# A change to a kernel

A Trainium2 kernel in Tile. Each change is traced through the code before it is run; then its result is given, and at the end why.

## The inputs

From the reference program:

~~~python
kernel_name = 'mk_pixart_seq_d4_seqx_r4_32abc5'
~~~

The reference program's inputs, by name, type and shape:

~~~text
x: float32 [16, 256, 256]
cond_1024: float32 [16, 256]
ctx_1024: float32 [16, 77, 256]
mask_BxS2_bf1: bool [16, 77]
mask_SxS_bk0: bool [256, 256]
L0_xcond_adaLN_W: float32 [256, 2304]
L0_xcond_adaLN_b: float32 [2304]
L0_xcond_norm1_w: float32 [256]
L0_xcond_qkv_W: float32 [256, 768]
L0_xcond_attn_out_W: float32 [256, 256]
L0_xcond_normc_w: float32 [256]
L0_xcond_cq_W: float32 [256, 256]
L0_xcond_ck_W: float32 [256, 256]
L0_xcond_cv_W: float32 [256, 256]
L0_xcond_co_W: float32 [256, 256]
L0_xcond_norm2_w: float32 [256]
L0_xcond_mlp_W1: float32 [256, 1024]
L0_xcond_mlp_b1: float32 [1024]
L0_xcond_mlp_W2: float32 [1024, 256]
L0_xcond_mlp_b2: float32 [256]
L1_xcond_Wq: float32 [256, 256]
L1_xcond_bq: float32 [256]
L1_xcond_Wkv: float32 [256, 512]
L1_xcond_bkv: float32 [512]
L1_xcond_Wp: float32 [256, 256]
L1_xcond_bp: float32 [256]
L1_xcond_Wss_q: float32 [256, 512]
L1_xcond_bss_q: float32 [512]
L1_xcond_Wss_kv: float32 [256, 512]
L1_xcond_bss_kv: float32 [512]
L2_xcond_W_mod: float32 [256, 1536]
L2_xcond_b_mod: float32 [1536]
L2_xcond_W_qkv: float32 [256, 768]
L2_xcond_b_qkv: float32 [768]
L2_xcond_W_proj: float32 [256, 256]
L2_xcond_b_proj: float32 [256]
L2_xcond_W_qc: float32 [256, 256]
L2_xcond_b_qc: float32 [256]
L2_xcond_W_kvc: float32 [256, 512]
L2_xcond_b_kvc: float32 [512]
L2_xcond_W_cproj: float32 [256, 256]
L2_xcond_b_cproj: float32 [256]
L2_xcond_W_mlp1: float32 [256, 1024]
L2_xcond_b_mlp1: float32 [1024]
L2_xcond_W_mlp2: float32 [1024, 256]
L2_xcond_b_mlp2: float32 [256]
L3_xcond_ln1_w: float32 [512, 256]
L3_xcond_ln1_b: float32 [512]
L3_xcond_ln2_w: float32 [512, 256]
L3_xcond_ln2_b: float32 [512]
L3_xcond_ln3_w: float32 [512, 256]
L3_xcond_ln3_b: float32 [512]
L3_xcond_qkv_w: float32 [768, 256]
L3_xcond_sa_out_w: float32 [256, 256]
L3_xcond_q_w: float32 [256, 256]
L3_xcond_k_w: float32 [256, 256]
L3_xcond_v_w: float32 [256, 256]
L3_xcond_ca_out_w: float32 [256, 256]
L3_xcond_ffn_w1: float32 [1024, 256]
L3_xcond_ffn_b1: float32 [1024]
L3_xcond_ffn_w2: float32 [256, 1024]
L3_xcond_ffn_b2: float32 [256]
~~~

## The kernel

This version passes the check below.

~~~python
from contextlib import ExitStack
import numpy as np
import concourse.bass as bass
import concourse.tile as tile
from concourse import mybir
from concourse.masks import make_identity
from concourse._compat import with_exitstack
F32 = mybir.dt.float32
U8 = mybir.dt.uint8
AF = mybir.ActivationFunctionType
ALU = mybir.AluOpType
AX = mybir.AxisListType
B, N, D, H, HD, LC, FF = 16, 256, 256, 16, 16, 77, 1024
P = 128
NT = N // P
NC = D // P
NF = FF // P
CT = B * LC
FLT_MAX = float(np.finfo(np.float32).max)
SCALE = 0.25
TW = 128 * 4
BLOCKS = {
    "a": [("q", 256), ("qr", 256), ("k", 256), ("kr", 256), ("v", 256), ("o", 256),
          ("cq", 256), ("ck", 256), ("cv", 256), ("co", 256)],
    "b": [("w1", 1024), ("w2", 1024)],
    "c": [("xq", 256), ("xk", 256), ("xv", 256), ("xo", 256),
          ("q", 256), ("k", 256), ("v", 256), ("o", 256),
          ("cq", 256), ("ck", 256), ("cv", 256), ("co", 256)],
    "d": [("w1", 1024), ("w2", 1024)],
    "e": [("q", 256), ("qr", 256), ("k", 256), ("kr", 256), ("v", 256), ("o", 256),
          ("cq", 256), ("cqr", 256), ("ck", 256), ("ckr", 256), ("cv", 256), ("co", 256)],
    "f": [("w1", 1024), ("w2", 1024)],
}
WMAX = 2 * 256 * 12
VECS = [("head", 8),
        ("m0a", 4), ("m0x", 4), ("m0m", 4), ("m1q", 4), ("m1k", 4),
        ("m2a", 4), ("m2m", 4), ("m3a", 4), ("m3x", 4), ("m3m", 4),
        ("n0a", 2), ("n0x", 2), ("n0m", 2),
        ("b1_0", 8), ("b1_2", 8), ("b1_3", 8),
        ("bq1", 2), ("bk1", 2), ("bq2", 2), ("bk2", 2), ("bqc2", 2), ("bkc2", 2)]
VOFF, _o = {}, 0
for _n, _c in VECS:
    VOFF[_n] = _o
    _o += _c
NV = _o
ROWS = ["g0a", "g0x", "g0m", "g2a", "g2m", "mlp0", "p1", "p2", "cp2", "mlp2", "mlp3", "v1", "v2", "vc2"]
ROW = {n: i for i, n in enumerate(ROWS)}
GATES = {"g0a": 0, "g0x": 1, "g0m": 2, "g2a": 3, "g2m": 4}
@with_exitstack
def pixart_kernel(ctx: ExitStack, tc: tile.TileContext, x, cond_t, ctx_in, mask_c, mask_s, tables, vecs, rows,
                  mod0, mod1, mod2, mod3, wa, wb, wc, wd, we, wf, out):
    nc = tc.nc
    PSUM = bass.MemoryType.PSUM
    BF16 = mybir.dt.bfloat16
    BIG = float(2.0 ** 120)
    const = ctx.enter_context(tc.tile_pool(name="const", bufs=1))
    wpool = ctx.enter_context(tc.tile_pool(name="weights", bufs=1))
    cpool = ctx.enter_context(tc.tile_pool(name="ctxT", bufs=2))
    work = ctx.enter_context(tc.tile_pool(name="work", bufs=2))
    small = ctx.enter_context(tc.tile_pool(name="small", bufs=4))
    ps_s = ctx.enter_context(tc.tile_pool(name="ps_s", bufs=2, space=PSUM))
    ps_e = ctx.enter_context(tc.tile_pool(name="ps_e", bufs=2, space=PSUM))
    ps_v = ctx.enter_context(tc.tile_pool(name="ps_v", bufs=1, space=PSUM))
    ps_m = ctx.enter_context(tc.tile_pool(name="ps_m", bufs=2, space=PSUM))
    ident = const.tile([P, P], F32, name="ident")
    make_identity(nc, ident)
    identb = const.tile([P, P], BF16, name="identb")
    nc.vector.tensor_copy(identb, ident)
    nhalf = const.tile([P, NT], F32, name="nhalf")
    nc.gpsimd.memset(nhalf, -0.5)
    onesb = const.tile([P, P], BF16, name="onesb")
    nc.gpsimd.memset(onesb, 1.0)
    condT = const.tile([P, NC, B], F32, name="condT")
    nc.sync.dma_start(condT, cond_t)
    vec = const.tile([P, NV], F32, name="vec")
    nc.sync.dma_start(vec, vecs)
    row = const.tile([B, D], F32, name="row")
    nc.sync.dma_start(row, rows)
    x_sb = const.tile([P, B, NT, D], F32, name="x_sb")
    mb = const.tile([P, NT, N], BF16, name="mb")
    mbT = const.tile([P, NT, N], BF16, name="mbT")
    kbm = const.tile([P, B, LC], BF16, name="kbm")
    kbT = const.tile([P, B], F32, name="kbT")
    tab = const.tile([P, 4, N], F32, name="tab")
    cos_k, sin_k, cos_q, sin_q = (tab[:, i, :] for i in range(4))
    scondT = const.tile([P, NC, B], F32, name="scondT")
    grow = const.tile([B, len(GATES), D], F32, name="grow")
    def vcol(name, i=0):
        return vec[:, VOFF[name] + i:VOFF[name] + i + 1]
    def pick(j, n):
        return ident[0:B, j:j + 1].to_broadcast([B, n])
    ident_x = ident.rearrange("p (r x) -> p x r", x=32)
    par = const.tile([P, 2], F32, name="par")
    spot = const.tile([P, 2], F32, name="spot")
    for p in range(2):
        nc.vector.tensor_reduce(par[:, p:p + 1], ident_x[:, HD * p:HD * p + HD, :], AX.XY, ALU.add)
        nc.vector.tensor_reduce(spot[:, p:p + 1], ident_x[:, HD * (1 - p), :], AX.X, ALU.add)
    open_ = const.tile([P, 2], F32, name="open_")
    nc.vector.tensor_scalar(open_, spot, -1.0, 1.0, ALU.mult, ALU.add)
    openq = const.tile([P, 2], F32, name="openq")
    nc.vector.tensor_scalar_mul(openq, open_, SCALE)
    hot = const.tile([P, 4, 32], F32, name="hot")
    nc.gpsimd.memset(hot, 0.0)
    for j in range(4):
        nc.gpsimd.memset(hot[:, j, j:j + 1], 1.0)
    mxs = []
    for j in range(3):
        m = const.tile([P, NT, 2, P], F32, name=f"mxt{j}")
        nc.gpsimd.memset(m, 0.0)
        mxs.append(m)
    qbias, kbias = {}, {}
    for n in ("bq1", "bq2", "bqc2"):
        t = const.tile([P, 2, NC], F32, name=f"qb_{n}")
        for p in range(2):
            nc.vector.tensor_scalar(t[:, p, :], vec[:, VOFF[n]:VOFF[n] + NC], openq[:, p:p + 1], None, ALU.mult)
        qbias[n] = t
    for n in ("bk1", "bk2", "bkc2"):
        t = const.tile([P, 2, NC], F32, name=f"kb_{n}")
        for p in range(2):
            nc.vector.tensor_scalar(t[:, p, :], vec[:, VOFF[n]:VOFF[n] + NC], par[:, p:p + 1], spot[:, p:p + 1],
                                    ALU.mult, ALU.add)
        kbias[n] = t
    def load_weights(src, block):
        tag = "wm" if len(BLOCKS[block]) == 2 else "wa"
        w = wpool.tile([P, 2 * 2048 if tag == "wm" else WMAX], F32, tag=tag, name=f"w_{block}")
        nc.sync.dma_start(w[:, 0:src.shape[1]], src)
        views, off = {}, 0
        for name, cols in BLOCKS[block]:
            if name == "w2":
                views[name] = w[:, off:off + NF * D].rearrange("p (c n) -> p c n", n=D)
                off += NF * D
            else:
                views[name] = w[:, off:off + NC * cols].rearrange("p (c n) -> p c n", n=cols)
                off += NC * cols
        return views
    mods = {}
    def modulation(name, src, col, width, shift_at, scale_at, c_t, bias, norm=None, gate=None):
        w = work.tile([P, NC, 768], F32, tag="wmod", bufs=1, name=f"wmod_{name}")
        nc.sync.dma_start(w[:, :, 0:width], src[:, :, col:col + width])
        ps = ps_m.tile([P, TW], F32, tag="m", name=f"psmod_{name}")
        ps4 = ps[:, 0:4 * B].rearrange("p (s b) -> p s b", b=B)
        for s, at in enumerate((shift_at, scale_at)):
            for c in range(NC):
                for k in range(NC):
                    nc.tensor.matmul(ps4[:, 2 * s + c, :], lhsT=w[:, k, at + c * P:at + (c + 1) * P], rhs=c_t[:, k, :],
                                     start=(k == 0), stop=(k == NC - 1))
        m = const.tile([P, 4, B], F32, name=f"mod_{name}")
        v = vec[:, VOFF[bias]:VOFF[bias] + 4].unsqueeze(2).to_broadcast([P, 4, B])
        nc.vector.tensor_tensor(m, ps4, v, ALU.add)
        if norm is None:
            nc.vector.tensor_scalar_add(m[:, 2:4, :], m[:, 2:4, :], 1.0)
        else:
            for c in range(NC):
                nc.vector.tensor_scalar(m[:, 2 + c, :], m[:, 2 + c, :], 1.0, vcol(norm, c), ALU.add, ALU.mult)
        mods[name] = m
        if gate is not None:
            pg = ps_m.tile([P, TW], F32, tag="m", name=f"psgate_{name}")
            nc.tensor.matmul(pg[0:B, 0:D], lhsT=pick(ROW[gate], B), rhs=row, start=True, stop=False)
            for k in range(NC):
                nc.tensor.matmul(pg[0:B, 0:D], lhsT=c_t[:, k, :], rhs=w[:, k, 512:768], start=False, stop=(k == NC - 1))
            nc.vector.tensor_copy(grow[:, GATES[gate], :], pg[0:B, 0:D])
    def norm_stats(src, parts, n, eps_list, name):
        st = small.tile([P, n, 6], F32, tag="st", name=f"st_{name}")
        mv = small.tile([P, n, 2], F32, tag="mv", name=f"mv_{name}")
        for t in range(n):
            nc.vector.bn_stats(st[0:parts, t, :], src[0:parts, t, :])
            nc.vector.bn_aggr(mv[0:parts, t, :], st[0:parts, t, :])
        rstds = []
        for i, eps in enumerate(eps_list):
            r = small.tile([P, n], F32, tag=f"rstd{i}", name=f"rstd{i}_{name}")
            nc.gpsimd.tensor_scalar_add(r[0:parts], mv[0:parts, :, 1], eps)
            nc.gpsimd.tensor_tensor(r[0:parts], r[0:parts], nhalf[0:parts, 0:n], ALU.pow)
            rstds.append(r)
        return mv, rstds
    def norm_steps(s, b, eps, mod, name):
        def stats():
            s["mv"], (s["rstd"],) = norm_stats(x_sb[:, b], P, NT, [eps], name)
        def scale():
            xn = work.tile([P, NT, D], F32, tag="xn", name=f"xn_{name}")
            for t in range(NT):
                nc.vector.tensor_scalar(xn[:, t, :], x_sb[:, b, t, :], s["mv"][:, t, 0:1], s["rstd"][:, t:t + 1],
                                        ALU.subtract, ALU.mult)
            s["xn"] = xn
        def turn():
            pt = ps_m.tile([P, NC, N], F32, tag="m", name=f"pt_{name}")
            for c in range(NC):
                for t in range(NT):
                    nc.tensor.transpose(pt[:, c, t * P:(t + 1) * P], s["xn"][:, t, c * P:(c + 1) * P], ident)
            xT = work.tile([P, NC, N], F32, tag="xT", name=f"xT_{name}")
            if mod is None:
                nc.scalar.copy(xT, pt)
            else:
                for c in range(NC):
                    nc.scalar.activation(xT[:, c, :], pt[:, c, :], AF.Identity,
                                         scale=mod[:, 2 + c, b:b + 1], bias=mod[:, c, b:b + 1])
            s["xT"] = xT
        return [stats, scale, turn]
    def context_T(names, epss):
        tiles = [cpool.tile([P, NC, CT], F32, tag="ctxT", name=f"ctxT_{n}") for n in names]
        for j in range(0, CT, P):
            rows_n = min(P, CT - j)
            c_in = work.tile([P, 1, D], F32, tag="cin", name=f"cin_{names[0]}_{j}")
            nc.sync.dma_start(c_in[0:rows_n, 0, :], ctx_in[j:j + rows_n, :])
            normed = [e for e in epss if e is not None]
            if normed:
                mv, rstds = norm_stats(c_in, rows_n, 1, normed, f"c{names[0]}_{j}")
            for i, eps in enumerate(epss):
                if eps is None:
                    src = c_in
                else:
                    src = work.tile([P, 1, D], F32, tag="cn", name=f"cn_{names[i]}_{j}")
                    nc.vector.tensor_scalar(src[0:rows_n, 0, :], c_in[0:rows_n, 0, :], mv[0:rows_n, 0, 0:1],
                                            rstds[normed.index(eps)][0:rows_n, 0:1], ALU.subtract, ALU.mult)
                pt = ps_m.tile([P, TW], F32, tag="m", name=f"ptc_{names[i]}_{j}")
                pt3 = pt[:, 0:NC * P].rearrange("p (c q) -> p c q", c=NC)
                for c in range(NC):
                    nc.tensor.transpose(pt3[:, c, 0:rows_n], src[0:rows_n, 0, c * P:(c + 1) * P],
                                        ident[0:rows_n, 0:rows_n])
                nc.scalar.copy(tiles[i][:, :, j:j + rows_n], pt3[:, :, 0:rows_n])
        return tiles
    def project_T(dst, w, xT, n):
        for g in range(NC):
            for k in range(NC):
                nc.tensor.matmul(dst[:, g, :], lhsT=w[:, k, g * P:(g + 1) * P], rhs=xT[:, k, :],
                                 start=(k == 0), stop=(k == NC - 1))
    def turned_part(w, xT, n, half, table, tag, name):
        ps = ps_m.tile([P, TW], F32, tag="m", name=f"ps{tag}_{name}")
        p3 = ps[:, 0:NC * n].rearrange("p (c n) -> p c n", n=n)
        project_T(p3, w, xT, n)
        reps = NC * (n // half)
        t = work.tile([P, reps, half], F32, tag=f"rope{tag}", bufs=1, name=f"r{tag}_{name}")
        nc.vector.tensor_tensor(t, ps[:, 0:NC * n].rearrange("p (u n) -> p u n", n=half),
                                table[:, 0:half].unsqueeze(1).to_broadcast([P, reps, half]), ALU.mult)
        return t.rearrange("p u n -> p (u n)")
    def query_steps(s, w, wr, bias, half, name):
        def new():
            s["qS"] = work.tile([P, NC, 2, N], F32, tag="qS", name=f"qS_{name}")
            return s["qS"]
        def plain():
            qS = new()
            ps = ps_m.tile([P, NC, N], F32, tag="m", name=f"psq_{name}")
            project_T(ps, w, s["xT"], N)
            if bias is None:
                for p in range(2):
                    nc.scalar.activation(qS[:, :, p, :], ps, AF.Copy, scale=openq[:, p:p + 1])
            else:
                for g in range(NC):
                    for p in range(2):
                        nc.scalar.activation(qS[:, g, p, :], ps[:, g, :], AF.Identity, scale=openq[:, p:p + 1],
                                             bias=qbias[bias][:, p, g:g + 1])
        def part1():
            s["r1"] = turned_part(w, s["xT"], N, half, cos_q, "1", f"q{name}")
        def part2():
            r2 = turned_part(wr, s["xT"], N, half, sin_q, "2", f"q{name}")
            q1 = work.tile([P, NC, N], F32, tag="q1", name=f"q1_{name}")
            nc.gpsimd.tensor_add(q1.rearrange("p c n -> p (c n)"), s["r1"], r2)
            qS = new()
            for p in range(2):
                nc.vector.tensor_scalar(qS[:, :, p, :], q1, open_[:, p:p + 1], None, ALU.mult)
        return [plain] if wr is None else [part1, part2]
    def key_steps(s, w, wr, src, n, bias, half, name):
        def plain():
            ps = ps_m.tile([P, TW], F32, tag="m", name=f"psk_{name}")
            p3 = ps[:, 0:NC * n].rearrange("p (c n) -> p c n", n=n)
            project_T(p3, w, src(), n)
            kz = s["kz"] = work.tile([P, NC, 2, n], F32, tag="kz", name=f"kz_{name}")
            if bias is None:
                for p in range(2):
                    nc.scalar.activation(kz[:, :, p, :], p3, AF.Identity, scale=par[:, p:p + 1],
                                         bias=spot[:, p:p + 1])
            else:
                for g in range(NC):
                    for p in range(2):
                        nc.scalar.activation(kz[:, g, p, :], p3[:, g, :], AF.Identity, scale=par[:, p:p + 1],
                                             bias=kbias[bias][:, p, g:g + 1])
        def part1():
            s["r1"] = turned_part(w, src(), n, half, cos_k, "1", f"k{name}")
        def part2():
            r2 = turned_part(wr, src(), n, half, sin_k, "2", f"k{name}")
            k1 = work.tile([P, NC, n], F32, tag="q1", name=f"k1_{name}")
            nc.gpsimd.tensor_add(k1.rearrange("p c n -> p (c n)"), s["r1"], r2)
            kz = s["kz"] = work.tile([P, NC, 2, n], F32, tag="kz", name=f"kz_{name}")
            for p in range(2):
                nc.vector.tensor_scalar(kz[:, :, p, :], k1, par[:, p:p + 1], spot[:, p:p + 1], ALU.mult, ALU.add)
        return [plain] if wr is None else [part1, part2]
    def value_steps(s, w, src, n, bias, name):
        def plain():
            nk = (n + P - 1) // P
            rows_n = min(n, P)
            v = work.tile([P, nk, H // 2, 3, HD], F32, tag="v", name=f"v_{name}")
            vf = v[0:rows_n].rearrange("p t h z w -> p (t h) z w")
            nc.gpsimd.memset(vf[:, :, 1, :], 0.0)
            ps = ps_m.tile([P, TW], F32, tag="m", name=f"psv_{name}")
            xT = src()
            for t in range(nk):
                o = ps[0:rows_n, t * D:(t + 1) * D]
                if bias is not None:
                    nc.tensor.matmul(o, lhsT=pick(ROW[bias], rows_n), rhs=row, start=True, stop=False)
                for k in range(NC):
                    nc.tensor.matmul(o, lhsT=xT[:, k, t * P:t * P + rows_n], rhs=w[:, k, :],
                                     start=(k == 0 and bias is None), stop=(k == NC - 1))
            nc.scalar.copy(vf[:, :, 0:3:2, :],
                           ps[0:rows_n, 0:nk * D].rearrange("p (h z w) -> p h z w", z=2, w=HD))
            s["v"] = v.rearrange("p t h z w -> p t h (z w)")
        return [plain]
    def residual_steps(s, b, lhsT, w, nk, bias, gate, name, parts=1):
        def part(i):
            if i == 0:
                s["po"] = ps_m.tile([P, NT, D], F32, tag="m", name=f"po_{name}")
            seq = [(t, k) for t in range(NT) for k in range(nk)]
            n = len(seq) // parts
            for t, k in seq[i * n:(i + 1) * n]:
                if k == 0 and bias is not None:
                    nc.tensor.matmul(s["po"][:, t, :], lhsT=pick(ROW[bias], P), rhs=row, start=True, stop=False)
                nc.tensor.matmul(s["po"][:, t, :], lhsT=lhsT(k, t), rhs=w[:, k, :],
                                 start=(k == 0 and bias is None), stop=(k == nk - 1))
        def gate_row():
            pg = ps_m.tile([P, TW], F32, tag="m", name=f"pg_{name}")
            nc.tensor.matmul(pg[:, 0:D], lhsT=pick(b, P), rhs=grow[:, GATES[gate], :], start=True, stop=True)
            s["gb"] = work.tile([P, 1, D], F32, tag="gb", name=f"gb_{name}")
            nc.scalar.copy(s["gb"][:, 0, :], pg[:, 0:D])
        def add():
            if gate is None:
                nc.vector.tensor_tensor(x_sb[:, b], x_sb[:, b], s["po"], ALU.add)
                return
            tmp = work.tile([P, NT, D], F32, tag="tmp", bufs=1, name=f"tmp_{name}")
            nc.vector.tensor_tensor(tmp, s["po"], s["gb"].to_broadcast([P, NT, D]), ALU.mult)
            nc.gpsimd.tensor_add(x_sb[:, b].rearrange("p t d -> p (t d)"), x_sb[:, b].rearrange("p t d -> p (t d)"),
                                 tmp.rearrange("p t d -> p (t d)"))
        steps = [(lambda i=i: part(i)) for i in range(parts)] + [add]
        return steps if gate is None else [gate_row] + steps
    def max_step(s, g, t, r, masked, name):
        def run():
            ps = ps_s.tile([P, 2, N], F32, tag="s", name=f"s_{name}")
            R = slice(32 * r, 32 * r + 32)
            if masked:
                nc.tensor.matmul(ps, lhsT=identb, rhs=mb[:, t, :].unsqueeze(1).to_broadcast([P, 2, N]),
                                 start=True, stop=False)
            for p in range(2):
                nc.tensor.matmul(ps[:, p, :], lhsT=s["qS"][R, g, p, t * P:(t + 1) * P], rhs=s["kz"][R, g, p, :],
                                 start=not masked, stop=not masked or p == 1)
            m = s["mx", g].rearrange("q t p c -> q t (p c)")
            at = HD + 32 * r
            nc.vector.tensor_reduce(m[:, t, at:at + P - HD + 1:P - HD], ps, AX.X, ALU.max, negate=True)
        return run
    def max_step_cross(s, g, r, b, masked, name):
        def run():
            full = ps_s.tile([P, TW], F32, tag="s", name=f"s_{name}")
            ps = full[:, 0:4 * LC].rearrange("p (u k) -> p u k", k=LC)
            R = slice(32 * r, 32 * r + 32)
            if masked:
                nc.tensor.matmul(ps, lhsT=onesb[32 * r:32 * r + 1, :],
                                 rhs=kbm[32 * r:32 * r + 1, b, :].unsqueeze(1).to_broadcast([1, 4, LC]),
                                 start=True, stop=False)
            for t in range(NT):
                for p in range(2):
                    nc.tensor.matmul(ps[:, 2 * t + p, :], lhsT=s["qS"][R, g, p, t * P:(t + 1) * P],
                                     rhs=s["kz"][R, g, p, :], start=not masked,
                                     stop=not masked or (t == NT - 1 and p == 1))
            m = s["mx", g].rearrange("q t p c -> q t (p c)")
            at = HD + 32 * r
            nc.vector.tensor_reduce(m[:, :, at:at + P - HD + 1:P - HD],
                                    ps.rearrange("q (t p) k -> q t p k", p=2), AX.X, ALU.max, negate=True)
        return run
    turn_no = [0]
    def max_begin(s, g):
        def run():
            s["mx", g] = mxs[turn_no[0] % len(mxs)]
            turn_no[0] += 1
        return run
    def max_turn(s, g, name):
        def run():
            pt = ps_m.tile([P, 2, N], F32, tag="m", name=f"mt_{name}")
            for p in range(2):
                for t in range(NT):
                    nc.tensor.transpose(pt[:, p, t * P:(t + 1) * P], s["mx", g][:, t, p, :], ident)
            qx = s["qx", g] = work.tile([P, 2, N], F32, tag="qx", bufs=3, name=f"qx_{name}")
            nc.vector.tensor_tensor(qx, s["qS"][:, g], pt, ALU.add)
        return run
    def exp_step(s, g, kc, r, n, masked, b, name):
        def run():
            ps = ps_e.tile([P, 2, N], F32, tag="e", name=f"se_{name}")
            R = slice(32 * r, 32 * r + 32)
            rows_n = min(n, P)
            whole = masked and n == N
            if whole:
                nc.tensor.matmul(ps, lhsT=identb, rhs=mbT[:, kc, :].unsqueeze(1).to_broadcast([P, 2, N]),
                                 start=True, stop=False)
            for p in range(2):
                nc.tensor.matmul(ps[0:rows_n, p, :], lhsT=s["kz"][R, g, p, kc * P:kc * P + rows_n],
                                 rhs=s["qx", g][R, p, :], start=not whole, stop=not whole or p == 1)
            e = s["e", g, kc, r] = work.tile([P, 2, N], F32, tag="e", bufs=9, name=f"e_{name}")
            if masked and n != N:
                nc.scalar.activation(e[0:rows_n], ps[0:rows_n], AF.Exp, bias=kbT[0:rows_n, b:b + 1])
            else:
                nc.scalar.activation(e[0:rows_n], ps[0:rows_n], AF.Exp)
        return run
    def weigh_step(s, g, kc, n, name):
        def run():
            nk = (n + P - 1) // P
            rows_n = min(n, P)
            if g == 0 and kc == 0:
                s["av"] = ps_v.tile([P, NC, N], F32, tag="av", name=f"av_{name}")
                s["sm"] = ps_v.tile([P, N], F32, tag="sm", name=f"sm_{name}")
            for p in range(2):
                for r in range(4):
                    nc.tensor.matmul(s["av"][32 * r:32 * r + 32, g, :],
                                     lhsT=s["v"][0:rows_n, kc, 4 * g + r, HD * p:HD * p + 32],
                                     rhs=s["e", g, kc, r][0:rows_n, p, :],
                                     start=(p == 0 and kc == 0), stop=(p == 1 and kc == nk - 1))
                for r in range(4):
                    nc.tensor.matmul(s["sm"][32 * r:32 * r + 32, :], lhsT=hot[0:rows_n, 2 * g + p, :],
                                     rhs=s["e", g, kc, r][0:rows_n, p, :],
                                     start=(g == 0 and p == 0 and kc == 0),
                                     stop=(g == NC - 1 and p == 1 and kc == nk - 1))
        return run
    def divide_steps(s, name):
        def take():
            s["avs"] = work.tile([P, NC, N], F32, tag="avs", bufs=1, name=f"avs_{name}")
            nc.scalar.copy(s["avs"], s["av"])
            s["sms"] = work.tile([P, N], F32, tag="sms", bufs=1, name=f"sms_{name}")
            nc.scalar.copy(s["sms"], s["sm"])
        def turn():
            pt = ps_m.tile([P, NT, P], F32, tag="m", name=f"st_{name}")
            for t in range(NT):
                nc.tensor.transpose(pt[:, t, :], s["sms"][:, t * P:(t + 1) * P], ident)
            rec = s["rec"] = small.tile([P, NT, NC, 8], F32, tag="rec", bufs=2, name=f"rec_{name}")
            for t in range(NT):
                nc.vector.reciprocal(rec[:, t].rearrange("q g (r p) -> q r g p", p=2),
                                     pt[:, t, :].rearrange("q (r x) -> q r x", x=32)[:, :, 0:4]
                                     .rearrange("q r (g p) -> q r g p", p=2))
            s["rx"] = work.tile([P, NT, NC, P], F32, tag="rx", bufs=1, name=f"rx_{name}")
            nc.vector.tensor_copy(s["rx"].rearrange("q t g (h w) -> q (t g h) w", w=HD),
                                  rec.rearrange("q t g h -> q (t g h)").unsqueeze(2)
                                  .to_broadcast([P, NT * NC * 8, HD]))
        def spread():
            pr = ps_m.tile([P, NC, N], F32, tag="m", name=f"pr_{name}")
            for g in range(NC):
                for t in range(NT):
                    nc.tensor.transpose(pr[:, g, t * P:(t + 1) * P],
                                        s["rx"][:, t, g, :], ident)
            s["oT"] = work.tile([P, NC, N], F32, tag="oT", name=f"oT_{name}")
            nc.vector.tensor_tensor(s["oT"], s["avs"], pr, ALU.mult)
        return [take, turn, spread]
    events = []
    lane = [0.0]
    def at(time, step):
        events.append((time, len(events), step))
    def emit():
        for _, _, step in sorted(events, key=lambda e: e[:2]):
            step()
        events.clear()
        lane[0] = 0.0
    class Block:
        def __init__(self, b, name, n, pre, w_o, bias_o, gate, masked=False):
            self.b, self.name, self.n, self.pre_of = b, name, n, pre
            self.w_o, self.bias_o, self.gate, self.masked = w_o, bias_o, gate, masked
            self.units = 8 if n == N else 4
            self.s = {}
        def place(self, t0, before):
            s, n, g_len = self.s, self.n, self.units
            nk = (n + P - 1) // P
            pre = self.pre_of(s, f"{self.name}{self.b}")
            for i, f in enumerate(pre):
                at(t0 - before + (i + 0.5) * before / (len(pre) + 1), f)
            for g in range(NC):
                tg = t0 + g * g_len
                at(tg - 0.5, max_begin(s, g))
                for j in range(g_len):
                    nm = f"{self.name}{self.b}_{g}{j}"
                    if n == N:
                        at(tg + j, max_step(s, g, j // 4, j % 4, self.masked, nm))
                    else:
                        at(tg + j, max_step_cross(s, g, j, self.b, self.masked, nm))
                te = tg + g_len
                at(te + 1.2, max_turn(s, g, f"{self.name}{self.b}_{g}"))
                te = lane[0] = max(te + 2.3, lane[0])
                for j in range(g_len):
                    at(te + j, exp_step(s, g, j // 4, j % 4, n, self.masked, self.b, f"{self.name}{self.b}_{g}{j}"))
                for kc in range(nk):
                    at(te + 4 * kc + 4.5, weigh_step(s, g, kc, n, f"{self.name}{self.b}"))
                lane[0] += g_len
            end = lane[0] + 1.2
            nm = f"{self.name}{self.b}"
            post = divide_steps(s, nm) + residual_steps(
                s, self.b, lambda k, t: s["oT"][:, k, t * P:(t + 1) * P], self.w_o, NC, self.bias_o, self.gate, nm)
            for i, f in enumerate(post):
                at(end + 1.4 * i, f)
            return end + 1.4 * len(post)
    def run_attention(kinds):
        done = {}
        nxt = [0] * len(kinds)
        t, last = 12.0, 12.0
        while any(i < B for i in nxt):
            best = None
            for j in range(len(kinds)):
                b = nxt[j]
                if b == B or (j and b >= nxt[j - 1]):
                    continue
                ready = done.get((j - 1, b), -1e9) + last
                if best is None or max(ready, t) < best[0] - 1e-6 or (max(ready, t) <= best[0] + 1e-6 and j > best[1]):
                    best = (max(ready, t), j)
            t0, j = best
            b = nxt[j]
            nxt[j] += 1
            blk = kinds[j](b)
            done[j, b] = blk.place(t0, last)
            last = 2.0 * blk.units
            t = t0 + last
        emit()
    def self_kind(w, eps, mod, half, biases, masked, gate, bias_o, name):
        bq, bk, bv = biases
        def make(b):
            def pre(s, nm):
                return (norm_steps(s, b, eps, mod, nm) + query_steps(s, w["q"], w.get("qr"), bq, half, nm)
                        + key_steps(s, w["k"], w.get("kr"), lambda: s["xT"], N, bk, half, nm)
                        + value_steps(s, w["v"], lambda: s["xT"], N, bv, nm))
            return Block(b, name, N, pre, w["o"], bias_o, gate, masked)
        return make
    def cross_kind(w, p_, eps, mod, rotary, ctxT, biases, masked, gate, bias_o, name):
        bq, bk, bv = biases
        def make(b):
            cT = ctxT[:, :, b * LC:(b + 1) * LC]
            def pre(s, nm):
                return (norm_steps(s, b, eps, mod, nm)
                        + key_steps(s, w[p_ + "k"], w[p_ + "kr"] if rotary else None, lambda: cT, LC, bk, LC, nm)
                        + value_steps(s, w[p_ + "v"], lambda: cT, LC, bv, nm)
                        + query_steps(s, w[p_ + "q"], w[p_ + "qr"] if rotary else None, bq, N, nm))
            return Block(b, name, LC, pre, w[p_ + "o"], bias_o, gate, masked)
        return make
    def run_mlp(w, eps, mod, func, b1, b2, gate, name, after=None):
        pools = ((ps_s, "s"), (ps_e, "e"))
        for b in range(B):
            s, nm, t0 = {}, f"{name}{b}", 12.0 * b
            for i, f in enumerate(norm_steps(s, b, eps, mod, nm)):
                at(t0 - 11 + 3 * i, f)
            hs = {}
            def hidden(i, s=s, hs=hs, nm=nm):
                pool, tag = pools[i % 2]
                ph = pool.tile([P, 2, N], F32, tag=tag, name=f"ph_{nm}_{i}")
                h = hs[i] = work.tile([P, 2, N], F32, tag="e", bufs=9, name=f"h_{nm}_{i}")
                for j in range(2):
                    f = 2 * i + j
                    for k in range(NC):
                        nc.tensor.matmul(ph[:, j, :], lhsT=w["w1"][:, k, f * P:(f + 1) * P], rhs=s["xT"][:, k, :],
                                         start=(k == 0), stop=(k == NC - 1))
                    nc.scalar.activation(h[:, j, :], ph[:, j, :], func, bias=vcol(b1, f))
            for i in range(4):
                at(t0 + 2 * i, lambda i=i, hidden=hidden: hidden(i))
            post = residual_steps(s, b, lambda k, t, hs=hs: hs[k // 2][:, k % 2, t * P:(t + 1) * P], w["w2"], NF,
                                  b2, gate, nm, parts=2)
            for i, f in enumerate(post):
                at(t0 + 8.5 + 2 * i, f)
            if after is not None:
                at(t0 + 8.5 + 2 * len(post), lambda b=b: after(b))
        emit()
    modulation("0a", mod0, 0, 768, 0, 256, condT, "m0a", norm="n0a", gate="g0a")
    for b in range(2):
        nc.sync.dma_start(x_sb[:, b], x[b].rearrange("(t p) d -> p t d", p=P))
    w = load_weights(wa, "a")
    nc.sync.dma_start(tab, tables)
    m8 = work.tile([P, NT, N], U8, tag="m8", bufs=1, name="m8")
    nc.sync.dma_start(m8, mask_s.rearrange("(t p) k -> p t k", p=P))
    mf = work.tile([P, NT, N], F32, tag="xn", name="mf")
    nc.vector.tensor_scalar(mf, m8, -1.0, BIG, ALU.add, ALU.mult)
    nc.vector.tensor_copy(mb, mf)
    pmt = ps_m.tile([P, NT, N], F32, tag="m", name="pmt")
    for c in range(NT):
        for t in range(NT):
            nc.tensor.transpose(pmt[:, c, t * P:(t + 1) * P], mf[:, t, c * P:(c + 1) * P], ident)
    nc.vector.tensor_copy(mbT, pmt)
    c8 = work.tile([P, B, LC], U8, tag="c8", bufs=1, name="c8")
    nc.sync.dma_start(c8.rearrange("p b k -> p (b k)"), mask_c.partition_broadcast(P))
    nc.vector.tensor_scalar(kbm, c8, -1.0, BIG, ALU.add, ALU.mult)
    pkb = ps_m.tile([P, TW], F32, tag="m", name="pkb")
    for b in range(B):
        nc.tensor.matmul(pkb[0:LC, b:b + 1], lhsT=kbm[0:1, b, :], rhs=onesb[0:1, 0:1], start=True, stop=True)
    nc.vector.tensor_copy(kbT[0:LC], pkb[0:LC, 0:B])
    for b in range(2, B):
        nc.sync.dma_start(x_sb[:, b], x[b].rearrange("(t p) d -> p t d", p=P))
    modulation("0x", mod0, 768, 768, 0, 256, condT, "m0x", norm="n0x", gate="g0x")
    (ctxT,) = context_T(["0"], [None])
    nob = (None, None, None)
    run_attention([
        self_kind(w, 1e-5, mods["0a"], P, nob, True, "g0a", None, "a"),
        cross_kind(w, "c", 1e-5, mods["0x"], False, ctxT, nob, True, "g0x", None, "ac"),
    ])
    modulation("0m", mod0, 1536, 768, 0, 256, condT, "m0m", norm="n0m", gate="g0m")
    w = load_weights(wb, "b")
    run_mlp(w, 1e-5, mods["0m"], AF.Gelu_apprx_tanh, "b1_0", "mlp0", "g0m", "b")
    nc.scalar.activation(scondT, condT, AF.Silu)
    modulation("1q", mod1, 0, 512, 256, 0, scondT, "m1q")
    modulation("1k", mod1, 512, 512, 256, 0, scondT, "m1k")
    modulation("2a", mod2, 0, 768, 0, 256, scondT, "m2a", gate="g2a")
    modulation("2m", mod2, 768, 768, 0, 256, scondT, "m2m", gate="g2m")
    w = load_weights(wc, "c")
    ctx1, ctx2 = context_T(["1", "2"], [1e-5, 1e-6])
    for c in range(NC):
        c3 = ctx1[:, c, :].rearrange("p (b k) -> p b k", k=LC)
        nc.vector.tensor_tensor(c3, c3, mods["1k"][:, 2 + c, :].unsqueeze(2).to_broadcast([P, B, LC]), ALU.mult)
        nc.vector.tensor_tensor(c3, c3, mods["1k"][:, c, :].unsqueeze(2).to_broadcast([P, B, LC]), ALU.add)
    run_attention([
        cross_kind(w, "x", 1e-5, mods["1q"], False, ctx1, ("bq1", "bk1", "v1"), False, None, "p1", "cx"),
        self_kind(w, 1e-6, mods["2a"], None, ("bq2", "bk2", "v2"), False, "g2a", "p2", "c"),
        cross_kind(w, "c", 1e-6, None, False, ctx2, ("bqc2", "bkc2", "vc2"), False, None, "cp2", "cc"),
    ])
    w = load_weights(wd, "d")
    run_mlp(w, 1e-6, mods["2m"], AF.Gelu_apprx_tanh, "b1_2", "mlp2", "g2m", "d")
    modulation("3a", mod3, 0, 512, 256, 0, condT, "m3a")
    modulation("3x", mod3, 512, 512, 256, 0, condT, "m3x")
    modulation("3m", mod3, 1024, 512, 256, 0, condT, "m3m")
    w = load_weights(we, "e")
    (ctxT,) = context_T(["3"], [None])
    run_attention([
        self_kind(w, 1e-5, mods["3a"], N, nob, False, None, None, "e"),
        cross_kind(w, "c", 1e-5, mods["3x"], True, ctxT, nob, False, None, None, "ec"),
    ])
    w = load_weights(wf, "f")
    run_mlp(w, 1e-5, mods["3m"], AF.Gelu, "b1_3", "mlp3", None, "f",
            after=lambda b: nc.sync.dma_start(out[b].rearrange("(t p) d -> p t d", p=P), x_sb[:, b]))
def _lay_out(i):
    f = {k: np.asarray(v) for k, v in i.items()}
    def kn(w):
        k, n = w.shape
        return np.ascontiguousarray(w.reshape(k // P, P, n).transpose(1, 0, 2))
    def flat(*ws):
        return np.concatenate([kn(w).reshape(P, -1) for w in ws], axis=1)
    turned = np.arange(D) ^ 8
    def cols(v):
        return v.reshape(-1, P).T
    L0, L1, L2, L3 = ({k[len(p):]: v for k, v in f.items() if k.startswith(p)}
                      for p in ("L0_xcond_", "L1_xcond_", "L2_xcond_", "L3_xcond_"))
    def thirds(w):
        return [w[:, j * D:(j + 1) * D] for j in range(w.shape[1] // D)]
    q0, k0, v0 = thirds(L0["qkv_W"])
    k1, v1 = thirds(L1["Wkv"])
    q2, k2, v2 = thirds(L2["W_qkv"])
    kc2, vc2 = thirds(L2["W_kvc"])
    q3, k3, v3 = thirds(L3["qkv_w"].T)
    cq3, ck3 = L3["q_w"].T, L3["k_w"].T
    b0, b2 = L0["adaLN_b"].reshape(9, D), L2["b_mod"].reshape(6, D)
    s1q, s1k = L1["bss_q"].reshape(2, D), L1["bss_kv"].reshape(2, D)
    s3 = [L3[f"ln{j}_b"].reshape(2, D) for j in (1, 2, 3)]
    bqkv2, bkv1, bkvc2 = L2["b_qkv"].reshape(3, D), L1["bkv"].reshape(2, D), L2["b_kvc"].reshape(2, D)
    v = {
        "head": np.eye(8, dtype=np.float32).repeat(HD, axis=1),
        "m0a": b0[0:2], "m0x": b0[3:5], "m0m": b0[6:8], "m1q": s1q[::-1], "m1k": s1k[::-1],
        "m2a": b2[0:2], "m2m": b2[3:5], "m3a": s3[0][::-1], "m3x": s3[1][::-1], "m3m": s3[2][::-1],
        "n0a": L0["norm1_w"], "n0x": L0["normc_w"], "n0m": L0["norm2_w"],
        "b1_0": L0["mlp_b1"], "b1_2": L2["b_mlp1"], "b1_3": L3["ffn_b1"],
        "bq1": L1["bq"], "bk1": bkv1[0], "bq2": bqkv2[0], "bk2": bqkv2[1], "bqc2": L2["b_qc"], "bkc2": bkvc2[0],
    }
    r = {
        "g0a": b0[2], "g0x": b0[5], "g0m": b0[8], "g2a": b2[2], "g2m": b2[5],
        "mlp0": L0["mlp_b2"], "p1": L1["bp"], "p2": L2["b_proj"], "cp2": L2["b_cproj"], "mlp2": L2["b_mlp2"],
        "mlp3": L3["ffn_b2"], "v1": bkv1[1], "v2": bqkv2[2], "vc2": bkvc2[1],
    }
    rows = np.zeros((B, D), np.float32)
    for n, j in ROW.items():
        rows[j] = r[n]
    inv_freq = (1.0 / np.float32(10000.0) ** (np.arange(0, HD, 2, dtype=np.float32) / HD)).astype(np.float32)
    ang = np.outer(inv_freq[np.arange(P) % 8], np.arange(N, dtype=np.float32)).astype(np.float32)
    sign = np.where(np.arange(P) % HD < 8, -1.0, 1.0).astype(np.float32)[:, None]
    cos, sin = np.cos(ang), np.sin(ang) * sign
    tables = np.stack([cos, sin, cos * np.float32(SCALE), sin * np.float32(SCALE)], axis=1).astype(np.float32)
    return {
        "x": f["x"],
        "cond_t": kn(f["cond_1024"].T),
        "ctx_in": f["ctx_1024"].reshape(CT, D),
        "mask_c": f["mask_BxS2_bf1"].reshape(CT),
        "mask_s": f["mask_SxS_bk0"],
        "tables": tables,
        "vecs": np.concatenate([cols(np.ascontiguousarray(v[n])) for n, _ in VECS], axis=1),
        "rows": rows,
        "mod0": kn(L0["adaLN_W"]),
        "mod1": kn(np.concatenate([L1["Wss_q"], L1["Wss_kv"]], axis=1)),
        "mod2": kn(L2["W_mod"]),
        "mod3": kn(np.concatenate([L3[f"ln{j}_w"].T for j in (1, 2, 3)], axis=1)),
        "wa": flat(q0, q0[:, turned], k0, k0[:, turned], v0, L0["attn_out_W"],
                   L0["cq_W"], L0["ck_W"], L0["cv_W"], L0["co_W"]),
        "wb": flat(L0["mlp_W1"], L0["mlp_W2"]),
        "wc": flat(L1["Wq"], k1, v1, L1["Wp"], q2, k2, v2, L2["W_proj"], L2["W_qc"], kc2, vc2, L2["W_cproj"]),
        "wd": flat(L2["W_mlp1"], L2["W_mlp2"]),
        "we": flat(q3, q3[:, turned], k3, k3[:, turned], v3, L3["sa_out_w"].T,
                   cq3, cq3[:, turned], ck3, ck3[:, turned], L3["v_w"].T, L3["ca_out_w"].T),
        "wf": flat(L3["ffn_w1"].T, L3["ffn_w2"].T),
    }
def kernel(**inputs):
    import concourse.bacc as _bacc
    import concourse.tile as _tile
    from concourse.bass_utils import run_bass_kernel_spmd as _run
    nc = _bacc.Bacc("TRN2", target_bir_lowering=False, num_devices=1)
    arrays, args = {}, []
    for name, a in _lay_out(inputs).items():
        a = np.ascontiguousarray(a)
        arrays[f"in_{name}_dram"] = a
        args.append(nc.dram_tensor(f"in_{name}_dram", a.shape, mybir.dt.from_np(a.dtype), kind="ExternalInput").ap())
    args.append(nc.dram_tensor("out_0_dram", (B, N, D), F32, kind="ExternalOutput").ap())
    with _tile.TileContext(nc) as tc:
        pixart_kernel(tc, *args)
    r = _run(nc, [arrays], core_ids=[0])
    return r.results[0]["out_0_dram"]
~~~

## The check

Each version is built for the chip and then run in the instruction-level simulator with its race detector on. The run must end, and the outputs must be finite and agree with the reference within bounds. A version can fail by a data race, a semaphore race, a deadlock, NaN or inf, wrong values, a read of memory that it has not written, or a refusal by the build. The simulator fills memory that was never written with NaN and refuses most reads of bytes that still belong to an earlier tile. Tile gives a tile its slot at its first write; tiles of one tag take their slots in the order in which the code first writes them, while other ready work may be reordered; a deadlock over slots is found when the kernel is built. The race detector takes semaphore waits and drains, with what follows from them, as order. Queue order serves between TensorE's matmuls and transposes, except in the row-tile case below; on another engine it does not order a compute instruction's write after an earlier compute instruction's read, whatever the distance. It also counts as data races, when nothing orders them, two engines on one PSUM bank and 32-partition quadrant, reads included; two matmuls from different row tiles of one tiling mode into one bank and quadrant; and two Pool instructions in which different Q7 cores both read or both write the same 16 partitions, the cores being counted from each operand's start partition. A wait on an engine's compute instruction covers its earlier compute instructions. Most reads of SBUF or PSUM bytes last written under another tensor's name are refused, padding included.

## Change 1, to the kernel above

~~~diff
--- before.py
+++ after.py
@@ -50,6 +50,7 @@
 def pixart_kernel(ctx: ExitStack, tc: tile.TileContext, x, cond_t, ctx_in, mask_c, mask_s, tables, vecs, rows,
                   mod0, mod1, mod2, mod3, wa, wb, wc, wd, we, wf, out):
     nc = tc.nc
+    ctx.enter_context(tc.manual_schedule())
     PSUM = bass.MemoryType.PSUM
     BF16 = mybir.dt.bfloat16
     BIG = float(2.0 ** 120)
@@ -104,7 +105,7 @@
     for j in range(4):
         nc.gpsimd.memset(hot[:, j, j:j + 1], 1.0)
     mxs = []
-    for j in range(3):
+    for j in range(2):
         m = const.tile([P, NT, 2, P], F32, name=f"mxt{j}")
         nc.gpsimd.memset(m, 0.0)
         mxs.append(m)
@@ -199,7 +200,7 @@
         tiles = [cpool.tile([P, NC, CT], F32, tag="ctxT", name=f"ctxT_{n}") for n in names]
         for j in range(0, CT, P):
             rows_n = min(P, CT - j)
-            c_in = work.tile([P, 1, D], F32, tag="cin", name=f"cin_{names[0]}_{j}")
+            c_in = work.tile([P, 1, D], F32, tag="gb", name=f"cin_{names[0]}_{j}")
             nc.sync.dma_start(c_in[0:rows_n, 0, :], ctx_in[j:j + rows_n, :])
             normed = [e for e in epss if e is not None]
             if normed:
@@ -208,7 +209,7 @@
                 if eps is None:
                     src = c_in
                 else:
-                    src = work.tile([P, 1, D], F32, tag="cn", name=f"cn_{names[i]}_{j}")
+                    src = work.tile([P, 1, D], F32, tag="sms", bufs=1, name=f"cn_{names[i]}_{j}")
                     nc.vector.tensor_scalar(src[0:rows_n, 0, :], c_in[0:rows_n, 0, :], mv[0:rows_n, 0, 0:1],
                                             rstds[normed.index(eps)][0:rows_n, 0:1], ALU.subtract, ALU.mult)
                 pt = ps_m.tile([P, TW], F32, tag="m", name=f"ptc_{names[i]}_{j}")
@@ -234,7 +235,7 @@
         return t.rearrange("p u n -> p (u n)")
     def query_steps(s, w, wr, bias, half, name):
         def new():
-            s["qS"] = work.tile([P, NC, 2, N], F32, tag="qS", name=f"qS_{name}")
+            s["qS"] = work.tile([P, NC, 2, N], F32, tag="qS", bufs=3, name=f"qS_{name}")
             return s["qS"]
         def plain():
             qS = new()
@@ -252,7 +253,7 @@
             s["r1"] = turned_part(w, s["xT"], N, half, cos_q, "1", f"q{name}")
         def part2():
             r2 = turned_part(wr, s["xT"], N, half, sin_q, "2", f"q{name}")
-            q1 = work.tile([P, NC, N], F32, tag="q1", name=f"q1_{name}")
+            q1 = work.tile([P, NC, N], F32, tag="q1", bufs=1, name=f"q1_{name}")
             nc.gpsimd.tensor_add(q1.rearrange("p c n -> p (c n)"), s["r1"], r2)
             qS = new()
             for p in range(2):
@@ -263,7 +264,7 @@
             ps = ps_m.tile([P, TW], F32, tag="m", name=f"psk_{name}")
             p3 = ps[:, 0:NC * n].rearrange("p (c n) -> p c n", n=n)
             project_T(p3, w, src(), n)
-            kz = s["kz"] = work.tile([P, NC, 2, n], F32, tag="kz", name=f"kz_{name}")
+            kz = s["kz"] = work.tile([P, NC, 2, n], F32, tag="kz", bufs=3, name=f"kz_{name}")
             if bias is None:
                 for p in range(2):
                     nc.scalar.activation(kz[:, :, p, :], p3, AF.Identity, scale=par[:, p:p + 1],
@@ -277,9 +278,9 @@
             s["r1"] = turned_part(w, src(), n, half, cos_k, "1", f"k{name}")
         def part2():
             r2 = turned_part(wr, src(), n, half, sin_k, "2", f"k{name}")
-            k1 = work.tile([P, NC, n], F32, tag="q1", name=f"k1_{name}")
+            k1 = work.tile([P, NC, n], F32, tag="q1", bufs=1, name=f"k1_{name}")
             nc.gpsimd.tensor_add(k1.rearrange("p c n -> p (c n)"), s["r1"], r2)
-            kz = s["kz"] = work.tile([P, NC, 2, n], F32, tag="kz", name=f"kz_{name}")
+            kz = s["kz"] = work.tile([P, NC, 2, n], F32, tag="kz", bufs=3, name=f"kz_{name}")
             for p in range(2):
                 nc.vector.tensor_scalar(kz[:, :, p, :], k1, par[:, p:p + 1], spot[:, p:p + 1], ALU.mult, ALU.add)
         return [plain] if wr is None else [part1, part2]
@@ -287,7 +288,7 @@
         def plain():
             nk = (n + P - 1) // P
             rows_n = min(n, P)
-            v = work.tile([P, nk, H // 2, 3, HD], F32, tag="v", name=f"v_{name}")
+            v = work.tile([P, nk, H // 2, 3, HD], F32, tag="v", bufs=3, name=f"v_{name}")
             vf = v[0:rows_n].rearrange("p t h z w -> p (t h) z w")
             nc.gpsimd.memset(vf[:, :, 1, :], 0.0)
             ps = ps_m.tile([P, TW], F32, tag="m", name=f"psv_{name}")
@@ -439,7 +440,7 @@
                 for t in range(NT):
                     nc.tensor.transpose(pr[:, g, t * P:(t + 1) * P],
                                         s["rx"][:, t, g, :], ident)
-            s["oT"] = work.tile([P, NC, N], F32, tag="oT", name=f"oT_{name}")
+            s["oT"] = work.tile([P, NC, N], F32, tag="oT", bufs=1, name=f"oT_{name}")
             nc.vector.tensor_tensor(s["oT"], s["avs"], pr, ALU.mult)
         return [take, turn, spread]
     events = []
@@ -559,7 +560,7 @@
         nc.sync.dma_start(x_sb[:, b], x[b].rearrange("(t p) d -> p t d", p=P))
     w = load_weights(wa, "a")
     nc.sync.dma_start(tab, tables)
-    m8 = work.tile([P, NT, N], U8, tag="m8", bufs=1, name="m8")
+    m8 = work.tile([P, NT, N], U8, tag="sms", bufs=1, name="m8")
     nc.sync.dma_start(m8, mask_s.rearrange("(t p) k -> p t k", p=P))
     mf = work.tile([P, NT, N], F32, tag="xn", name="mf")
     nc.vector.tensor_scalar(mf, m8, -1.0, BIG, ALU.add, ALU.mult)
@@ -569,7 +570,7 @@
         for t in range(NT):
             nc.tensor.transpose(pmt[:, c, t * P:(t + 1) * P], mf[:, t, c * P:(c + 1) * P], ident)
     nc.vector.tensor_copy(mbT, pmt)
-    c8 = work.tile([P, B, LC], U8, tag="c8", bufs=1, name="c8")
+    c8 = work.tile([P, B, LC], U8, tag="gb", name="c8")
     nc.sync.dma_start(c8.rearrange("p b k -> p (b k)"), mask_c.partition_broadcast(P))
     nc.vector.tensor_scalar(kbm, c8, -1.0, BIG, ALU.add, ALU.mult)
     pkb = ps_m.tile([P, TW], F32, tag="m", name="pkb")
~~~

### Trace

1. The diff, hunk by hunk.
   - `ctx.enter_context(tc.manual_schedule())` is entered before the pools. By its name, the printed order becomes the issue order.
   - `mxs`: three const tiles become two.
   - `c_in`: tag `cin` to `gb` (2 slots).
   - `src` in `context_T`: tag `cn` to `sms`, bufs=1.
   - `qS`, `kz` (two sites) and `v`: 2 to 3 slots.
   - `q1`/`k1`: tag `q1`, 2 to 1 slot.
   - `oT`: 2 to 1 slot.
   - `m8`: own tag to `sms`. `c8`: own tag to `gb`.
   - No PSUM tile, matmul or operand shape is edited.

2. Space, in bytes per partition. Growth: `qS` 4096, `kz` 4096, `v` 2·8·3·16·4 = 3072, and `gb` slots rising from 1024 to 1232 twice, 416. Sum 11680. Savings: one `mxt` 2048, `q1` 2048, `oT` 2048, `cin` 2048, `cn` 2048, `m8` 512, `c8` 1232. Sum 11984. The net is about 304 less, and rounding of slots moves this only by tens of bytes. PSUM stays at 2+2+2+2 = 8 banks. The bufs values within each shared tag agree: `sms` 1 at all three sites, `gb` 2, `q1` 1, `kz` 3.

3. Event times, needed because a fixed order leaves no room for a release printed after the write that waits for it. Phase "a": self blocks at t0 = 12, 28, 44, 60; `done` for block 0 is 47.9, so cross0 becomes ready at 63.9 and is placed at 76. Then cross1 84, cross2 92, self4 100, cross3 116, self5 124. For self0 the exp steps start at 22.3, and `lane` ends at 38.3. With length L (16 or 8), `lane` leaves each block at t0+L+10.3; cross0 gets te = max(82.3, 86.3) = 86.3, again t0+10.3. So the lag is at most 10.3 and does not grow.

4. Does `kz` have a slot at each write? Last read is the last exp step of g=1, t0+L+9.3. The tile three blocks later is written in its `pre`, whose window opens at or after T(n+2), at least t0+L+8. For a cross block with before=8 and six steps, `kz` is step 3: +4, so t0+L+12. Middle trip: cross2 writes at 88, self3's exps end at 85.3. Self4 writes at 97.8, cross0's end at 93.3. Rotary cross in phase "e" writes `kz` at 4.5·8/9 = +4.0, again 12 against 9.3. The order holds.

5. Does `v` hold? Last read is the last weigh step, t0+L+10.8. The write three blocks on comes at +5.14 (plain cross) or +4.9 (rotary), so t0+L+12.9 at the earliest. Cross2 writes at 89.1 against self3's 86.8; self4 at 98.7 against cross0's 94.8. `qS` ends at `max_turn`, t0+L+1.2, far earlier. No write precedes the release it needs.

6. One slot for `q1`: the Pool add writes it and both vector ops read it within the same `part2`. Each `pre` window ends before the next opens, so the order is q part1, q part2, k part1, k part2, and `r1` (already one slot) is never overtaken. Closed by the `for p in range(2)` loops that end each step.

7. One slot for `oT`: written at end+2.8 in `spread`, last read by `part` at end+4.2 (ungated) or end+5.6 (gated). The next block's `spread` is at least 8 later. `avs`, `sms`, `rx` are consumed within 2.8 of `take`. `av`/`sm`: `take` is at lane+1.2, the last weigh at lane+0.5, the next block's first weigh at lane+4.5 or later. All are in order.

8. Two `mxs` tiles: can a later group overwrite maxima before they are transposed? A group writes from tg and is transposed at tg+len+1.2. The following group takes the other tile; the one after writes no earlier than tg+len+4. For cross0, writes 76..79, turn 81.2, cross0 g1 from 80 in the other tile, cross1 g0 from 84. The columns 16+32r and 128+32r are rewritten for both t in every group and the rest stays zero from the memset, so reuse leaves no stale value. `max_begin` runs at emission, in sorted time, so alternation follows the groups.

9. Fixed order and the unchanged tags. `qx`, 3 slots: after a self block, the cross g1 turn comes at tg+17.2 with self g1 live until 17.3, giving exactly three live. The next turn is at 21.2. `e`, 9 slots: about five live at each weigh. In the gated MLPs four `h` tiles plus the next block's first at 12 make five before part two at 12.5.

10. PSUM tag `m`, 2 slots, is the tight one: `po` lives from `part` to `add`, 1.4 later. Up to two other `m` tiles may be written in between when `pre` steps are 0.889 apart. Does the second need `po`'s slot? Slots come from a free pool, and each of those tiles is consumed by the last lines of its own step (`turned_part`, `value_steps`, `max_turn`). So one other tile is live beside `po`. Two `po` tiles cannot overlap, because ends are 8 or more apart. In the MLP `po` lives 10.5 to 14.5 (8.5 to 12.5 where `gate` is None), while the `turn` steps fall at 7 and 19. No cycle is found.

11. Shared tags across kinds. `m8` is filled by DMA over all 512 bytes and read once by the vector op into `mf`; `sms` next serves `cn`, then attention. `cn` writes `0:rows_n` and the transposes read `0:rows_n`, including the last 80 rows. `c8` is fully written through `partition_broadcast`, read into `kbm`, and gone before `c_in`. `c_in` reads only `0:rows_n`. In `context_T` with two names, `src` for the first is transposed before the second write. Every byte read is written under its own name.

12. Races. Tile still emits waits for slot reuse, and program order still defines every dependency. Score tiles from different row tiles reuse a `ps_s` bank only after the vector reduce of the previous tile, and a `ps_e` bank only after the exp. Pool operands all start at partition 0, so core ownership matches. The Trainium skill, "SBUF", allows the uint8 start at any address, and slot starts are aligned for F32.

13. Weighing. The riskiest new access is the `v` write with three slots in a fixed order: 12.9 against 10.8, closed by the `(i + 0.5) * before / (len(pre) + 1)` placement. The remaining doubt is how `manual_schedule` treats slots, which is not printed. The forecast is that the changed version passes.

Verdict before the run: it passes the check (chance of passing: 86 in 100).

### Result

The version passed the check. It also gave the right result on a Trainium2 chip.

## Why change 1 passed

A near version deadlocked:

~~~text
DeadlockException: Deadlock detected!
Tile wmod_1q_10692 (needed by I-10693, InstDMACopy from kernel.py::140) is waiting for a slot of tag 'wmod' of pool 'work' (bufs=1); all of that tag's slots are held by wmod_0m_9421.
Tile v_ac1_1732 (needed by I-1733, InstMemset from kernel.py::293) is waiting for a slot of tag 'v' of pool 'work' (bufs=2); all of that tag's slots are held by v_a3_1213, v_ac0_1469.
Tile kz_ac1_1716 (needed by I-1717, InstActivation from kernel.py::270) is waiting for a slot of tag 'kz' of pool 'work' (bufs=2); all of that tag's slots are held by kz_a3_1180, kz_ac0_1437.
[cut]
~~~

From that version to this one (the hunks that bear on the fault; 8 others are left out):

~~~diff
--- before.py
+++ after.py
@@ -265,5 +265,5 @@
             p3 = ps[:, 0:NC * n].rearrange("p (c n) -> p c n", n=n)
             project_T(p3, w, src(), n)
-            kz = s["kz"] = work.tile([P, NC, 2, n], F32, tag="kz", name=f"kz_{name}")
+            kz = s["kz"] = work.tile([P, NC, 2, n], F32, tag="kz", bufs=3, name=f"kz_{name}")
             if bias is None:
                 for p in range(2):
@@ -279,7 +279,7 @@
         def part2():
             r2 = turned_part(wr, src(), n, half, sin_k, "2", f"k{name}")
-            k1 = work.tile([P, NC, n], F32, tag="q1", name=f"k1_{name}")
+            k1 = work.tile([P, NC, n], F32, tag="q1", bufs=1, name=f"k1_{name}")
             nc.gpsimd.tensor_add(k1.rearrange("p c n -> p (c n)"), s["r1"], r2)
-            kz = s["kz"] = work.tile([P, NC, 2, n], F32, tag="kz", name=f"kz_{name}")
+            kz = s["kz"] = work.tile([P, NC, 2, n], F32, tag="kz", bufs=3, name=f"kz_{name}")
             for p in range(2):
                 nc.vector.tensor_scalar(kz[:, :, p, :], k1, par[:, p:p + 1], spot[:, p:p + 1], ALU.mult, ALU.add)
@@ -289,5 +289,5 @@
             nk = (n + P - 1) // P
             rows_n = min(n, P)
-            v = work.tile([P, nk, H // 2, 3, HD], F32, tag="v", name=f"v_{name}")
+            v = work.tile([P, nk, H // 2, 3, HD], F32, tag="v", bufs=3, name=f"v_{name}")
             vf = v[0:rows_n].rearrange("p t h z w -> p (t h) z w")
             nc.gpsimd.memset(vf[:, :, 1, :], 0.0)
~~~

Under `tc.manual_schedule()` a write whose slot is released only by a later printed step can deadlock, because the work that would free the slot may itself stand behind that write. The message shows this for `kz` and `v`, whose tiles are written in a block's `pre` and read until its last `exp_step` and `weigh_step`.

In the first attention phase self3 starts at 60, cross0 at 76 and cross1 at 84. Cross1 writes `kz` at 80 and `v` at about 81.1. Self3's last exp step comes at 85.3 and its last weigh step at 86.8, and cross0 is still live. Three tiles of each tag are therefore needed at once.

The near version kept two slots, and its message names this set: `kz_ac1` held up by `kz_a3` and `kz_ac0`, and `v_ac1` by `v_a3` and `v_ac0`. Not every such overlap is fatal: cross0 wrote `kz` at 68, before self2's last exp step at 69.3, yet the message shows `kz_ac0` holding a slot. Likely each engine keeps its own order, and TensorE could still finish self2's reads there. The lines with `tag="kz", bufs=3` and `tag="v", bufs=3` supply the third. The fourth tile, cross2's, comes at 88 and about 89.1, after self3's reads. The `wmod_1q` line is likely a consequence, since its tag is the same in both versions.

The rule comes from the message and the code. The passing kernel had two slots but no manual schedule, so other ready work could be reordered. The cuts of `q1` and `oT` to one slot hold because each tile is consumed before the next is written.

The trace in hindsight. The forecast was right. Steps 4 and 5 decided it, and their figures recount, though they never show that two slots would fail.

- Step 3, "lane leaves each block at t0+L+10.3": false. The first cross block of phase "c", t0 = 12 and L = 8, leaves at 26.3, which is t0+L+6.3. The bound of 10.3 stands.
- Step 3, "a fixed order leaves no room for a release printed after the write that waits for it": too strong. In the near version `kz_ac0` (68) and `v_ac0` (about 70.3) got slots with two per tag, though self2's last reads are printed at 69.3 and 70.8.
- Step 6, "so the order is q part1, q part2, k part1, k part2": false for `cross_kind`, which lists `key_steps` first and `query_steps` last.
- Step 11, "`sms` next serves `cn`, then attention": false. `context_T(["0"], [None])` makes no `cn`, so phase "a" attention uses `sms` first.

The near run and the pass settle step 13's doubt, a guess at `manual_schedule` from its name: slot waits are kept, and a write printed before the release it needs can deadlock at build.

To carry over. When a Tile kernel is put on a manual schedule, count for each tag, at the printed place of every new tile's first write, the tiles whose last read is still to come, and compare that count with the tag's slots, above all where a long block is followed by short ones.
